# Reordering the output-projection matmuls, with small moves of one reduce chunk and one conv centre-tap step in the unit schedule

A Trainium2 kernel in raw Bass, reviewed for correctness before it was run.

## The reference

~~~python
import numpy as np
import jax
import jax.numpy as jnp
def _softmax(x, axis=-1):
    return jax.nn.softmax(x, axis=axis)
def _gelu(x):
    return jax.nn.gelu(x, approximate=True)
def _silu(x):
    return jax.nn.silu(x)
def _sigmoid(x):
    return jax.nn.sigmoid(x)
def _layernorm(x, axis=-1, eps=1e-5):
    m = jnp.mean(x, axis=axis, keepdims=True)
    v = jnp.var(x, axis=axis, keepdims=True)
    return (x - m) / jnp.sqrt(v + eps)
def _scatter_add(tgt, idx, src, axis=0):
    return tgt.at[idx].add(src)
def _segment_sum(src, seg, n):
    return jax.ops.segment_sum(src, seg, n)
kernel_name = 'mk_conv_seq_d1_conv_nchw512_bafcd7'
def setup_inputs(seed: int = 0):
    np.random.seed(seed)
    _w = jnp.asarray
    def _rec_inputs():
        import jax
        import jax.numpy as jnp
        _gk = jax.random.key(seed)
        x = -0.000125 + 0.9999 * jax.random.normal(jax.random.fold_in(_gk, 1), (16, 512, 64, 64), jnp.float32)
        return x
    x = _rec_inputs()
    def _L0_conv_setup():
        import jax, jax.numpy as jnp
        import numpy as np
        from jax import lax
        IN_DIM = 512
        MID = IN_DIM // 2
        HEADS = 8
        B, H, W = (16, 64, 64)
        BN_EPS = 1e-05
        NORM_EPS = 1e-12
        key = jax.random.key(seed)
        ks = jax.random.split(key, 16)
        r = lambda k, shape, s=0.02: jax.random.normal(k, shape, dtype=jnp.float32) * s
        return {'x': jax.random.normal(ks[0], (B, IN_DIM, H, W), dtype=jnp.float32), 'reduce_w': r(ks[1], (MID, IN_DIM)), 'reduce_b': jnp.zeros((MID,), jnp.float32), 'dw_w': r(ks[2], (MID, 1, 3, 3), 0.1), 'dw_b': jnp.zeros((MID,), jnp.float32), 'bn_gamma': jnp.ones((MID,), jnp.float32), 'bn_beta': jnp.zeros((MID,), jnp.float32), 'bn_mean': r(ks[3], (MID,), 0.1), 'bn_var': jnp.ones((MID,), jnp.float32), 'gate_w1': r(ks[4], (MID // 8, MID)), 'gate_b1': jnp.zeros((MID // 8,), jnp.float32), 'gate_w2': r(ks[5], (MID, MID // 8)), 'gate_b2': jnp.zeros((MID,), jnp.float32), 'temperature': jnp.ones((HEADS, 1, 1), jnp.float32), 'post_w': r(ks[6], (IN_DIM, 2 * MID)), 'post_b': jnp.zeros((IN_DIM,), jnp.float32)}
    _L0_conv_all = _L0_conv_setup()
    _L0_conv_in = {k: v for k, v in _L0_conv_all.items() if k in ('reduce_w', 'reduce_b', 'dw_w', 'dw_b', 'bn_gamma', 'bn_beta', 'bn_mean', 'bn_var', 'gate_w1', 'gate_b1', 'gate_w2', 'gate_b2', 'temperature', 'post_w', 'post_b', )}
    del _L0_conv_all
    return {
        "x": x,
        "L0_conv_reduce_w": _L0_conv_in["reduce_w"],
        "L0_conv_reduce_b": _L0_conv_in["reduce_b"],
        "L0_conv_dw_w": _L0_conv_in["dw_w"],
        "L0_conv_dw_b": _L0_conv_in["dw_b"],
        "L0_conv_bn_gamma": _L0_conv_in["bn_gamma"],
        "L0_conv_bn_beta": _L0_conv_in["bn_beta"],
        "L0_conv_bn_mean": _L0_conv_in["bn_mean"],
        "L0_conv_bn_var": _L0_conv_in["bn_var"],
        "L0_conv_gate_w1": _L0_conv_in["gate_w1"],
        "L0_conv_gate_b1": _L0_conv_in["gate_b1"],
        "L0_conv_gate_w2": _L0_conv_in["gate_w2"],
        "L0_conv_gate_b2": _L0_conv_in["gate_b2"],
        "L0_conv_temperature": _L0_conv_in["temperature"],
        "L0_conv_post_w": _L0_conv_in["post_w"],
        "L0_conv_post_b": _L0_conv_in["post_b"],
    }
def reference(x, L0_conv_reduce_w, L0_conv_reduce_b, L0_conv_dw_w, L0_conv_dw_b, L0_conv_bn_gamma, L0_conv_bn_beta, L0_conv_bn_mean, L0_conv_bn_var, L0_conv_gate_w1, L0_conv_gate_b1, L0_conv_gate_w2, L0_conv_gate_b2, L0_conv_temperature, L0_conv_post_w, L0_conv_post_b):
    import jax
    import jax.numpy as jnp
    def _L0_conv_ref(x, reduce_w, reduce_b, dw_w, dw_b, bn_gamma, bn_beta, bn_mean, bn_var, gate_w1, gate_b1, gate_w2, gate_b2, temperature, post_w, post_b):
        import jax, jax.numpy as jnp
        import numpy as np
        from jax import lax
        IN_DIM = 512
        MID = IN_DIM // 2
        HEADS = 8
        B, H, W = (16, 64, 64)
        BN_EPS = 1e-05
        NORM_EPS = 1e-12
        Bsz, C, Hh, Ww = x.shape
        xr = jnp.einsum('bchw,oc->bohw', x, reduce_w) + reduce_b[:, None, None]
        xr = lax.conv_general_dilated(xr, dw_w, (1, 1), 'SAME', feature_group_count=MID, dimension_numbers=('NCHW', 'OIHW', 'NCHW'))
        xr = xr + dw_b[:, None, None]
        inv = bn_gamma / jnp.sqrt(bn_var + BN_EPS)
        xr = (xr - bn_mean[:, None, None]) * inv[:, None, None] + bn_beta[:, None, None]
        xr = jax.nn.relu(xr)
        fft_feat = jnp.fft.fft2(xr, norm='ortho')
        HWn = Hh * Ww
        qkv = fft_feat.reshape(Bsz, HEADS, MID // HEADS, HWn)
        nrm = jnp.sqrt(jnp.sum(jnp.abs(qkv) ** 2, axis=-1, keepdims=True))
        qn = qkv / jnp.maximum(nrm, NORM_EPS)
        attn = jnp.einsum('bhcn,bhdn->bhcd', qn, qn)
        attn = attn * temperature
        attn = jax.nn.softmax(attn.real, axis=-1)
        out = jnp.einsum('bhcd,bhdn->bhcn', attn, qkv.real)
        out = out.reshape(Bsz, MID, Hh, Ww).astype(jnp.complex64)
        out = jnp.fft.ifft2(out, norm='ortho').real
        g = jnp.mean(xr, axis=(-2, -1))
        g = jax.nn.relu(g @ gate_w1.T + gate_b1)
        g = jax.nn.sigmoid(g @ gate_w2.T + gate_b2)
        gated = g[:, :, None, None] * xr
        fwm = jnp.fft.ifft2(fft_feat * jnp.fft.fft2(gated)).real
        fused = jnp.concatenate([out, fwm], axis=1)
        y = jnp.einsum('bchw,oc->bohw', fused, post_w) + post_b[:, None, None] + x
        return y
    def _gn(v, G=32, eps=1e-5):
        B_, C_, H_, W_ = v.shape
        g = v.reshape(B_, G, C_ // G, H_, W_)
        m = jnp.mean(g, axis=(2, 3, 4), keepdims=True)
        s = jnp.var(g, axis=(2, 3, 4), keepdims=True)
        return ((g - m) / jnp.sqrt(s + eps)).reshape(v.shape)
    def _ln_c(v, eps=1e-6):
        m = jnp.mean(v, axis=1, keepdims=True)
        s = jnp.var(v, axis=1, keepdims=True)
        return (v - m) / jnp.sqrt(s + eps)
    def _ln_t(v, eps=1e-5):
        m = jnp.mean(v, axis=-1, keepdims=True)
        s = jnp.var(v, axis=-1, keepdims=True)
        return (v - m) / jnp.sqrt(s + eps)
    def _to_tokens(v):
        B_, C_, H_, W_ = v.shape
        return v.reshape(B_, C_, H_ * W_).transpose(0, 2, 1)
    def _from_tokens(t, like):
        B_, C_, H_, W_ = like.shape
        return t.transpose(0, 2, 1).reshape(B_, C_, H_, W_)
    x = _L0_conv_ref(x, L0_conv_reduce_w, L0_conv_reduce_b, L0_conv_dw_w, L0_conv_dw_b, L0_conv_bn_gamma, L0_conv_bn_beta, L0_conv_bn_mean, L0_conv_bn_var, L0_conv_gate_w1, L0_conv_gate_b1, L0_conv_gate_w2, L0_conv_gate_b2, L0_conv_temperature, L0_conv_post_w, L0_conv_post_b)
    return x
_drawn_inputs = setup_inputs
def setup_inputs(seed=0):
    import zlib
    import numpy as np
    out = dict(_drawn_inputs(seed))
    spreads = {'L0_conv_reduce_b': (0.0, 0.1),
     'L0_conv_dw_b': (0.0, 0.1),
     'L0_conv_bn_gamma': (1.0, 0.2),
     'L0_conv_bn_beta': (0.0, 0.1),
     'L0_conv_bn_var': (1.0, 0.2),
     'L0_conv_gate_b1': (0.0, 0.8),
     'L0_conv_gate_b2': (0.0, 0.481),
     'L0_conv_temperature': (1.0, 0.6),
     'L0_conv_post_b': (0.0, 0.1)}
    factors = {'L0_conv_reduce_w': 6.675, 'L0_conv_gate_w1': 8.0, 'L0_conv_gate_w2': 8.0}
    for name, (base, spread) in spreads.items():
        noise = np.random.default_rng([zlib.crc32(name.encode()), seed]).standard_normal(out[name].shape)
        drawn = base * np.exp(spread * noise) if base else spread * noise
        out[name] = jnp.asarray(drawn.astype(out[name].dtype))
    for name, factor in factors.items():
        out[name] = (out[name] * factor).astype(out[name].dtype)
    return out
~~~

## The kernel before

This version passed the check below.

Parts that the change does not touch are left out, as marked.

~~~python
from contextlib import ExitStack
import numpy as np
import concourse.bass as bass
from concourse import mybir
F32 = mybir.dt.float32
F32R = mybir.dt.float32r
ALU = mybir.AluOpType
ACT = mybir.ActivationFunctionType
AX_X = mybir.AxisListType.X
P = 128
S = 64
CH = 512
NCH = S * S // CH
BN_EPS = 1e-5
NORM_EPS = 1e-12
TAPS = [0, 1, 2, 3, 5, 6, 7, 8]
CONV_ROWS = 16
NCONV = S // CONV_ROWS
CONV_OPS = len(TAPS) * 2
CONV_EARLY = 16
CONV_PER_POST = [4, 3]
TSLOTS = 4
PSLOTS = 3
def fourier_matrices():
# ... lines 25 to 38 left out
    d2s = lane.reshape(P, P)
    d3 = np.block([[c, s], [-s, c]])
    back = np.stack([2 * c[:32, :], -2 * s[:32, :]], axis=1)
    back[0, 0, :], back[0, 1, :] = 1 / 8, alt
    unlane = np.zeros((2, S, 2, S))
    for r in range(2):
        unlane[0, 32 * r:32 * r + 32, r, :] = back[:, 0, :]
        unlane[1, 32 * r:32 * r + 32, r, :] = back[:, 1, :]
    d3s = unlane.reshape(P, P)
    d4 = np.einsum("krw,ab->krabw", back, eye2).reshape(P, P)
    return np.stack([d1, d2, d2s, d3, d3s, d4], axis=1).astype(np.float32)
D1, D2, D2S, D3, D3S, D4 = range(6)
def conv_before(p):
    return min(CONV_EARLY + sum(CONV_PER_POST[n % 2] for n in range(p)), CONV_OPS * NCONV)
def unit_order(with_next):
    order = [("CS", 0), ("T1", 0), ("R1", 0)]
    next_chunk = 0
    def reduce_next():
        nonlocal next_chunk
        if with_next:
            order.append(("A", next_chunk))
        next_chunk += 1
    for i in range(1, 8):
        order.append(("T1", i))
        order.append(("D1", i - 1))
        if i % 4 < 3:
            order.append(("R1", i))
        if i in (2, 4, 6):
            reduce_next()
    order += [("D1", 7)]
    for j in range(8 + 3):
        if j < 8:
            order.append(("T2", j))
        if 1 <= j < 9:
            order.append(("D2", j - 1))
        if 2 <= j < 10:
            order.append(("T3", j - 2))
        if 3 <= j:
            order.append(("D3", j - 3))
        if j in (1, 3, 6, 8):
            reduce_next()
    order += [("W", 0), ("T4", 0), ("T4", 1)]
    reduce_next()
    order += [("D4", 0)]
    for i in range(8):
        if 1 <= i < 7:
            order.append(("T4", i + 1))
        order.append(("P0", i))
        if i + 1 < 8:
            order.append(("D4", i + 1))
        order.append(("P1", i))
    assert next_chunk == NCH
    return order
def build(nc, x, reduce_wt, dw, channel, bias_out, gate_w1t, gate_b1, gate_w2t, post_wt, fourier, identity, out):
    B = x.shape[0]
    KT = x.shape[1] // P
    CT = reduce_wt.shape[2] // P
    HG = gate_w1t.shape[2]
    order, order_last = unit_order(True), unit_order(False)
    PRE = NCH
    PER = len(order)
    assert PER % PSLOTS == 0
    place = {u: n for n, u in enumerate(order)}
    place_last = {u: n for n, u in enumerate(order_last)}
    transposed = {u: n for n, u in enumerate([u for u in order if u[0] in ("T1", "R1", "T2", "T3", "T4")])}
    used_by = {"T1": "D1", "R1": "D1", "T2": "D2", "T3": "D3", "T4": "D4"}
    made = list(transposed)
    for n, u in enumerate(made):
        if n >= TSLOTS:
            v = made[n - TSLOTS]
            for pl in (place, place_last):
                assert pl[(used_by[v[0]], v[1])] < pl[u]
    with ExitStack() as ctx:
        def sb(name, shape, dt=F32):
            return ctx.enter_context(nc.sbuf_tensor(name, shape, dt))
        def psum(name, shape):
            return ctx.enter_context(nc.psum_tensor(name, shape, F32))
        def sem(name):
            return ctx.enter_context(nc.semaphore(name))
        padded = sb("padded", [P, CT, S + 2, S + 2])
        xr = sb("xr", [P, CT, S + 1, S])
        EW = (S // 2 + 1) * S + 2
        eh = sb("eh", [P, CT, EW], F32R)
        el = sb("el", [P, CT, EW], F32R)
        Y = sb("Y", [P, CT, S, S])
        wrh = sb("wrh", [P, KT, CT * P], F32R)
        wrl = sb("wrl", [P, KT, CT * P], F32R)
        pw1 = sb("pw1", [P, CT, KT * P])
        pwh = sb("pwh", [P, CT, KT * P], F32R)
        pwl = sb("pwl", [P, CT, KT * P], F32R)
        wah = sb("wah", [P, CT, KT * P], F32R)
        wal = sb("wal", [P, CT, KT * P], F32R)
# ... lines 131 to 133 left out
        tt = sb("tt", [P, TSLOTS, 1024])
        fxh = sb("fxh", [P, 2 * CT, CH], F32R)
        fxl = sb("fxl", [P, 2 * CT, CH], F32R)
        packed = sb("packed", [P, 2, 2])
        Z = sb("Z", [P, 8, 3, S])
        xs = sb("xs", [P, 2, KT, CH])
        edge = sb("edge", [P, CT, S // 2])
        z0 = sb("z0", [P, KT, S // 2])
# ... lines 142 to 175 left out
        pw_raw = tt[:, 1].rearrange("p (t n) -> p t n", t=CT)
        pslot = psum("pslot", [P, PSLOTS, 1024])
        pgram = psum("pgram", [P, 512])
        psmall = psum("psmall", [P, 512])
# ... lines 180 to 216 left out
        def position(u, b, last):
            return PRE + (place_last if last else place)[u] + PER * b
        def slot(u, last):
            return (PRE + (place_last if last else place)[u]) % PSLOTS
        def wait_filled(eng, u, b, last=False):
            eng.wait_ge(filled, position(u, b, last) + 1)
        def wait_emptied(eng, u, b, last=False):
            n = PRE + (place_last if last else place)[u]
            eng.wait_ge(emptied[n % PSLOTS], n // PSLOTS + 1 + (PER // PSLOTS) * b)
        block = ctx.enter_context(nc.Block())
# ... lines 227 to 232 left out
        SMALL_STEPS = {}
        SMALL_NAMES = ["tot", "tsq", "nmaxed", "rn", "rnt", "rdiag0", "rdiag", "edge0", "edge1", "gplus", "gate",
                       "scores", "nmax", "rsum", "attn"]
        SMALL_WEIGHTS = [1, 1, 1, 1, 1, 1, 1, 1, 1, 1, 1, 19, 1, 1, 8]
# ... lines 237 to 240 left out
        SMALL_PER = at
        def small_at(name, b):
            return SMALL_STEPS[name] + SMALL_PER * b
        E_PER = 2 * 3 * CT
        MIRRORED_PER = 5 * CT
        def mirrored_at(i):
            return MIRRORED_PER // CT * (i // 4) + (2, 3, 5)[i % 4]
        XS_PER = 16 * (NCH // 2)
        RES_PER = 32 * (NCH // 2)
        @block.sync
        def _(sp):
            for dst, src in ((wr_raw, reduce_wt), (dw_sb[:], dw), (cv[:], channel), (po_b[:], bias_out),
                             (g1_sb[:], gate_w1t), (g2_sb[:], gate_w2t), (gb1[:], gate_b1),
                             (pw1[:], post_wt[:, 0:CT]), (pw_raw, post_wt[:, CT:2 * CT]),
                             (dft[:], fourier), (ident[:], identity)):
                sp.dma_start(dst, src).then_inc(consts_in, 16)
            def pixels(t, b, start, n):
                return t[b].rearrange("(t p) h w -> p t (h w)", p=P)[:, :, start:start + n]
            def load_x(b, k):
                sp.dma_start(xs[:, k % 2], pixels(x, b, CH * k, CH)).then_inc(xs_full[k % 2], 16)
            HALF = CH // 2
            LOWER = S * S // 2
# ... lines 263 to 273 left out
            def batch(b, last, more):
                if not last:
                    for k in range(2, NCH):
                        sp.wait_ge(x_low, k - 1 + NCH * (b + 1))
# ... lines 278 to 301 left out
            with sp.Fori(0, B - 2) as b:
                batch(b, False, True)
            batch(B - 2, False, False)
            for k in range(2):
                for half in range(2):
                    load_res(B - 1, k, half)
            batch(B - 1, True, False)
        @block.gpsimd
        def _(pool):
# ... lines 311 to 315 left out
        def _(pe):
            pe.wait_ge(consts_in, 16 * 11)
            pe.wait_ge(cleared, 4)
            def split_product(dst, w, v, first=True, last=True):
                for n, (a, c) in enumerate(((0, 0), (0, 1), (1, 0))):
                    mm = nc.tensor.matmul(dst, w[a], v[c], start=first and n == 0, stop=last and n == 2,
                                          skip_group_check=True)
                return mm
            def reduce_chunk(k, slot_k, x_count):
                pe.wait_ge(x_low, x_count)
                for m in range(CT):
                    for t in range(KT):
                        cols = slice(P * m, P * (m + 1))
                        mm = split_product(pslot[:, slot_k, CH * m:CH * (m + 1)], (wrh[:, t, cols], wrl[:, t, cols]),
                                           (fxh[:, t, :], fxl[:, t, :]), t == 0, t == KT - 1)
                mm.then_inc(filled, 1)
            pe.wait_ge(prep_act, 3)
            pe.wait_ge(prep_dve, 6)
            for k in range(NCH):
                if k >= PSLOTS:
                    pe.wait_ge(emptied[k % PSLOTS], k // PSLOTS)
                reduce_chunk(k, k % PSLOTS, k + 1)
            def rows_of(image, ct, row, n):
                return image[:, ct].rearrange("p h w -> p (h w)")[:, S * row:S * (row + n)]
            def batch(b, last):
                pl = place_last if last else place
                def begin(u, *sources):
                    n = PRE + pl[u]
                    need = {n % PSLOTS: n // PSLOTS}
# ... lines 345 to 347 left out
                    for k in sorted(need):
                        pe.wait_ge(emptied[k], need[k] + (PER // PSLOTS) * b)
                    return n % PSLOTS
                def transposes(u, part, tiles=8, sources=()):
                    k = begin(u, *sources)
                    for n in range(tiles):
                        t = nc.tensor.transpose(pslot[:, k, P * n:P * (n + 1)], part(n), ident[:])
                    t.then_inc(filled, 1)
                def transform(u, source, matrix, more=None):
                    ts = transposed[source] % TSLOTS
                    k = begin(u, source)
                    for n in range(8):
                        dst, m = pslot[:, k, P * n:P * (n + 1)], dft[:, matrix(n), :]
                        if u[0] == "D4":
                            dst = pslot[:, k, CH * (n // 4):CH * (n // 4 + 1)].rearrange(
                                "p (a g w) -> p a g w", a=2, g=4)[:, :, n % 4, :]
                            m = m.rearrange("p (a w) -> p a w", a=2)
                        mm = nc.tensor.matmul(dst, tt[:, ts, P * n:P * (n + 1)], m, start=(n % 4 == 0), stop=True,
                                              skip_group_check=True)
                    if more is not None:
                        mm = more(mm)
                    mm.then_inc(filled, 1)
                for u in (order_last if last else order):
                    kind, i = u
                    ct, q = i // 4, i % 4
                    if kind == "A":
                        reduce_chunk(i, begin(u), i + 1 + NCH * (b + 1))
                    elif kind == "CS":
                        pe.wait_ge(small, small_at("tot", b))
                        for t in range(CT):
                            mm = nc.tensor.matmul(psmall[0:HG, 0:1], g1_sb[:, t, :], tot[:, t:t + 1],
                                                  start=(t == 0), stop=(t == CT - 1))
                        mm.then_inc(gate_mm, 1)
                        pe.wait_ge(small, small_at("rdiag", b))
                        k = begin(u)
                        mm = nc.tensor.matmul(pslot[:, k, 0:CT * P], ones[:], rdiag[:].rearrange("p a b -> p (a b)"),
                                              start=True, stop=True)
                        mm.then_inc(filled, 1)
                    elif kind == "T1":
                        if i == 0:
                            pe.wait_ge(relu_done, NCONV * CT * (b + 1))
                        transposes(u, lambda n: rows_of(xr, ct, 16 * q + 2 * n, 2))
                    elif kind == "R1":
                        pe.wait_ge(e_sum, 2 * (3 * ct + q + 1) + E_PER * b)
                        transposes(u, lambda n: tt[:, transposed[u] % TSLOTS, P * n:P * (n + 1)], 8 if q < 2 else 1)
                    elif kind == "D1":
                        def gram(mm):
                            if q < 3:
                                pe.wait_ge(mirrored, mirrored_at(i) + MIRRORED_PER * b)
                                ta, tb = transposed[("T1", i)] % TSLOTS, transposed[("R1", i)] % TSLOTS
                                rows = slice(0, P if q < 2 else S)
                                for n in range(8 if q < 2 else 1):
                                    mm = nc.tensor.matmul(pgram[:, P * ct:P * (ct + 1)], tt[rows, ta, P * n:P * (n + 1)],
                                                          tt[rows, tb, P * n:P * (n + 1)], start=(i == 0 and n == 0),
                                                          stop=(q == 2), skip_group_check=True)
                            return mm
                        transform(u, ("T1", i), lambda n: D1, gram)
                    elif kind == "T2":
                        transposes(u, lambda n: rows_of(Y, ct, 16 * q + 2 * n, 2), sources=[("D1", 4 * ct + 3)])
                        if i == 1:
                            pe.wait_ge(hid_ready, b + 1)
                            for t in range(CT):
                                mm = nc.tensor.matmul(psmall[:, 1 + t:2 + t], g2_sb[:, P * t:P * (t + 1)], hid[:],
                                                      start=True, stop=True)
                            mm.then_inc(gate_mm, 1)
                    elif kind == "D2":
                        transform(u, ("T2", i), lambda n: D2S if q == 0 and n == 0 else D2)
                    elif kind == "T3":
                        if q == 0:
                            pe.wait_ge(z_re, ct + 1 + CT * b)
                        pe.wait_ge(z_done, i + 1 + 8 * b)
                        transposes(u, lambda n: Z[:, n, 1:3].rearrange("p r k -> p (r k)"))
                    elif kind == "D3":
                        transform(u, ("T3", i), lambda n: D3S if q == 0 and n == 0 else D3)
                    elif kind == "W":
                        pe.wait_ge(small, small_at("attn", b))
                        k = begin(u)
                        for t in range(CT):
                            mm = nc.tensor.matmul(pslot[:, k, 512 * t:512 * t + KT * P], attn[:, t, :],
                                                  pw1[:, t, :], start=True, stop=True)
                        mm.then_inc(filled, 1)
                    elif kind == "T4":
                        transposes(u, lambda n: Y[:, n // 4].rearrange("p k h -> p (k h)")[:, 4 * i + n % 4::32],
                                   sources=[("D3", 7)])
                    elif kind == "D4":
                        transform(u, ("T4", i), lambda n: D4)
                    else:
                        half = int(kind[1])
                        if i == 0 and half == 0:
                            wait_emptied(pe, ("W", 0), b, last)
                            pe.wait_ge(edge_ready, b + 1)
                            for o in range(KT):
                                for t in range(CT):
                                    for w in (wah, wal):
                                        mm = nc.tensor.matmul(psmall[:, 128 + 32 * o:160 + 32 * o],
                                                              w[:, t, P * o:P * (o + 1)].bitcast(F32), edge[:, t, :],
                                                              start=(t == 0 and w is wah), stop=(t == 1 and w is wal))
                            mm.then_inc(edge_mm, 1)
                            pe.wait_ge(e_low, 3 * CT * (b + 1))
                        k = begin(u, ("D4", i), ("W", 0))
                        for m in range(2):
                            o = 2 * half + m
                            dst = pslot[:, k, CH * m:CH * (m + 1)]
                            cols = slice(P * o, P * (o + 1))
                            for t in range(CT):
                                split_product(dst, (pwh[:, t, cols], pwl[:, t, cols]),
                                              (fxh[:, CT * (i % 2) + t, :], fxl[:, CT * (i % 2) + t, :]),
                                              first=(t == 0), last=False)
                            for t in range(CT):
                                w = (wah[:, t, cols], wal[:, t, cols])
                                split_product(dst[:, 0:CH // 2], w, [part[:, t, 4 * S * i:4 * S * (i + 1)] for part in (eh, el)],
                                              first=False, last=(t == CT - 1))
                                top = S * (S // 2 - 4 * i) + S
                                v = [part[:, t, top:top - CH // 2:-1] for part in (eh, el)]
                                mm = split_product(dst[:, CH // 2:CH], w, v, first=False, last=(t == CT - 1))
                        mm.then_inc(filled, 1)
            with pe.Fori(0, B - 1) as b:
                batch(b, False)
            batch(B - 1, True)
        @block.scalar
        def _(act):
            act.wait_ge(consts_in, 16 * 11)
            act.wait_ge(prep_dve, 1)
            nc.scalar.activation(t_b[:], t_a[:], ACT.Sqrt).then_inc(prep_act, 1)
            nc.scalar.activation(wrh[:], wr_raw, ACT.Copy).then_inc(prep_act, 1)
            nc.scalar.activation(pwh[:], pw_raw, ACT.Copy).then_inc(prep_act, 1)
            act.wait_ge(cleared, 4)
            def split_high(k, full_count, count):
                if count:
                    act.wait_ge(filled, count)
                act.wait_ge(xs_full[k % 2], full_count)
                nc.scalar.activation(fxh[:], xs[:, k % 2], ACT.Copy).then_inc(x_high, 1)
            def pad_chunk(k, slot_k):
                for m in range(CT):
                    a = nc.scalar.activation(
                        padded[:, m, 1 + 8 * k:9 + 8 * k, 1:S + 1],
                        pslot[:, slot_k, CH * m:CH * (m + 1)].rearrange("p (h w) -> p h w", w=S),
                        ACT.Identity, bias=cv[:, REDUCE_B, m:m + 1])
                a.then_inc(emptied[slot_k], 1)
            def centre(j):
                for t in range(CT):
                    nc.scalar.activation(conv_out(t, j), conv_view(t, j, 4), ACT.Copy,
                                         scale=dw_sb[:, t, 4:5]).then_inc(centred, 1)
            def relu(j, base):
                act.wait_ge(tapped, CONV_OPS * (j + 1) + base)
                for t in range(CT):
                    nc.scalar.activation(conv_out(t, j), conv_out(t, j), ACT.Relu, scale=bn_s[:, t:t + 1],
                                         bias=bn_b[:, t:t + 1], accum_out=sums[:, t, j:j + 1]).then_inc(relu_done, 1)
            def squares(j, base):
                act.wait_ge(relu_done, CT * (j + 1) + base)
                for t in range(CT):
                    for half in range(2):
                        n = 2 * (CT * j + t) + half
                        if not (isinstance(base, int) and base + n == 0):
                            act.wait_ge(stats, n + 2 * base)
                        r = CONV_ROWS * j + 8 * half
                        nc.scalar.activation(pgram[:].rearrange("p (h w) -> p h w", w=S), xr[:, t, r:r + 8, :],
                                             ACT.Square, accum_out=ssq[:, t, 2 * j + half:2 * j + half + 1]).then_inc(stats, 1)
            for k in range(NCH):
                split_high(k, 16 * (k // 2 + 1), k)
                act.wait_ge(filled, k + 1)
                pad_chunk(k, k % PSLOTS)
                act.wait_ge(emptied[k % PSLOTS], k // PSLOTS + 1)
                if k % 2 == 1:
                    centre(k // 2)
            act.wait_ge(prep_dve, 4)
            for j in range(NCONV):
                relu(j, 0)
                squares(j, 0)
            def batch(b, last):
                wait = lambda u: wait_filled(act, u, b, last)
                done_taps = CONV_OPS * NCONV * (b + 1)
                done_relu = NCONV * CT * (b + 1)
                relu_at = [next(p for p in range(2 * NCH) if conv_before(p) >= CONV_OPS * (j + 1))
                           for j in range(NCONV)]
                def copy_tile(u):
                    k = slot(u, last)
                    nc.scalar.activation(tt[:, transposed[u] % TSLOTS, :], pslot[:, k, :],
                                         ACT.Copy).then_inc(emptied[k], 1)
                def split_next(k):
                    if not last and k < NCH:
                        position_before = position(("A", k - 1), b, last) + 1 if k else None
                        if k:
                            act.wait_ge(filled, position_before)
                        act.wait_ge(xs_full[k % 2], 16 * (k // 2 + 1) + XS_PER * (b + 1))
                        nc.scalar.activation(fxh[:], xs[:, k % 2], ACT.Copy).then_inc(x_high, 1)
                for u in (order_last if last else order):
                    kind, i = u
                    ct, q = i // 4, i % 4
                    if kind in ("CS", "T3", "R1"):
                        if kind == "R1":
                            at, n = (1024 * q, 1024) if q < 2 else (2048, S + 2)
                            blk = 3 * ct + q
                            act.wait_ge(e_sum, 2 * (blk + 1) + E_PER * b)
                            nc.scalar.activation(eh[:, ct, at:at + n], tt[:, transposed[u] % TSLOTS, 0:n],
                                                 ACT.Copy).then_inc(e_high, 1)
                            if i == 1:
                                split_next(0)
                        if kind == "CS":
                            act.wait_ge(small, small_at("tsq", b))
                            nc.scalar.activation(nrm[:], tsq[:], ACT.Sqrt).then_inc(nrm_ready, 1)
                            act.wait_ge(gate_mm, 1 + 2 * b)
                            nc.scalar.activation(hid[:], psmall[0:HG, 0:1], ACT.Relu, bias=gb1[:],
                                                 scale=1.0 / (S * S)).then_inc(hid_ready, 1)
                        continue
                    if kind in ("P0", "P1"):
                        p = 2 * i + int(kind[1])
                        if p == 0:
                            act.wait_ge(edge_mm, b + 1)
                            nc.scalar.activation(z0[:].rearrange("p a b -> p (a b)"), psmall[:, 128:256],
                                                 ACT.Copy).then_inc(edge_out, 1)
                        for j in range(NCONV):
                            if not last and p == relu_at[j]:
                                relu(j, done_taps)
                                squares(j, done_relu)
                        continue
                    wait(u)
                    k = slot(u, last)
                    if kind in ("T1", "T2", "T4"):
                        copy_tile(u)
                    elif kind == "A":
                        pad_chunk(i, k)
                        split_next(i + 1)
                        if i in (3, 4, 6, 7):
                            wait_emptied(act, ("A", i), b)
                            if i == 3:
                                wait_emptied(act, ("A", 2), b)
                                centre(0)
                            elif i == 4:
                                centre(1)
                            elif i == 6:
                                wait_emptied(act, ("A", 5), b)
                                wait_emptied(act, ("A", 4), b)
                                centre(2)
                            else:
                                centre(3)
                    elif kind == "D1":
                        dst = Y[:, ct, :, 16 * q:16 * q + 16].rearrange("p k (n a) -> p k n a", a=2)
                        src = pslot[:, k, :].rearrange("p (n k a) -> p k n a", n=8, a=2)
                        nc.scalar.activation(dst, src, ACT.Copy).then_inc(emptied[k], 1)
                    elif kind == "D2":
                        v = pslot[:, k, :].rearrange("p (n r k) -> p n r k", n=8, r=2)
                        if i >= 1:
                            wait(("T3", i - 1))
                        nc.scalar.activation(Z[:, :, 0:2, :], v, ACT.Copy).then_inc(emptied[k], 1)
                        wait_emptied(act, u, b, last)
                        if q == 0:
                            nc.scalar.activation(packed[:], Z[:, 0, 0:2, 0:S:32], ACT.Square).then_inc(packed_sq, 1)
                            act.wait_ge(packed_sq, ct + 1 + CT * b)
                        act.wait_ge(z_im, i + 1 + 8 * b)
                        nc.scalar.activation(Z[:, :, 0:2, :], Z[:, :, 0:2, :], ACT.Square).then_inc(sq_ready, 1)
                        if i == 1:
                            act.wait_ge(gate_mm, 2 + 2 * b)
                            for t in range(CT):
                                a = nc.scalar.activation(gexp[:, t:t + 1], psmall[:, 1 + t:2 + t], ACT.Exp,
                                                         scale=-1.0, bias=ng_b2[:, t:t + 1])
                            a.then_inc(gexp_ready, 1)
                        if i == 3:
                            act.wait_ge(small, small_at("nmax", b))
                            for t in range(CT):
                                a = nc.scalar.activation(expd[:, t, :], scores[:, t, :], ACT.Exp,
                                                         bias=nmax[:, t:t + 1], accum_out=esum[:, t:t + 1])
                                a.then_inc(exp_ready, 1)
                    elif kind == "D3":
                        dst = Y[:, ct, 16 * q:16 * q + 16, :].rearrange("p k h -> p (k h)")
                        nc.scalar.activation(dst, pslot[:, k, :], ACT.Copy).then_inc(emptied[k], 1)
                    elif kind == "W":
                        nc.scalar.activation(wah[:].rearrange("p a b -> p (a b)"), pslot[:, k, :], ACT.Copy,
                                             scale=0.5).then_inc(w_high, 1)
                    elif kind == "D4":
                        if i == 0:
                            act.wait_ge(small, small_at("gate", b))
                        for t in range(CT):
                            a = nc.scalar.activation(
                                fxh[:, CT * (i % 2) + t, :], pslot[:, k, CH * t:CH * (t + 1)],
                                ACT.Copy, scale=gate[:, t:t + 1])
                        a.then_inc(f_high, 1)
            with act.Fori(0, B - 1) as b:
                batch(b, False)
            batch(B - 1, True)
        @block.vector
        def _(dve):
# ... lines 630 to 642 left out
            nc.vector.tensor_tensor(wrl[:], wr_raw, wrh[:].bitcast(F32), ALU.subtract).then_inc(prep_dve, 1)
            nc.vector.tensor_tensor(pwl[:], pw_raw, pwh[:].bitcast(F32), ALU.subtract).then_inc(prep_dve, 1)
            def split_low(k, count):
                dve.wait_ge(x_high, count)
                nc.vector.tensor_tensor(fxl[:], xs[:, k % 2], fxh[:].bitcast(F32), ALU.subtract).then_inc(x_low, 1)
            def conv_step(n, base, centre_base, chunks=None):
                j, tap, t = n // CONV_OPS, TAPS[n % CONV_OPS // CT], n % CT
                if n % CONV_OPS == 0:
                    dve.wait_ge(centred, CT * (j + 1) + centre_base)
                    if chunks is not None:
                        c = min(2 * j + 2, NCH - 1)
                        dve.wait_ge(emptied[c % PSLOTS], c // PSLOTS + 1)
# ... lines 655 to 665 left out
            def batch(b, last):
# ... lines 667 to 671 left out
                def step(ins, name=None, wait_for=True):
                    count[0] += 1
                    ins.then_inc(small, 1)
                    if name is not None:
                        assert SMALL_STEPS[name] == count[0], (name, count[0])
                    if wait_for:
                        dve.wait_ge(small, count[0] + SMALL_PER * b)
                def e_block(blk, b):
# ... lines 680 to 684 left out
                    t, r = blk // 3, 16 * (blk % 3)
                    n = 16 if r < 32 else 2
                    dst = tt[:, transposed[u] % TSLOTS, 0:S * n].rearrange("p (h w) -> p h w", w=S)
                    top = S - r
                    nc.vector.tensor_tensor(dst[:, :, 1:S], xr[:, t, r:r + n, 1:S],
                                            xr[:, t, top:top - n:-1, S - 1:0:-1], ALU.add).then_inc(e_sum, 1)
                    nc.vector.tensor_tensor(dst[:, :, 0], xr[:, t, r:r + n, 0],
                                            xr[:, t, top:top - n:-1, 0], ALU.add).then_inc(e_sum, 1)
                def conv_early(n):
                    if last:
                        return
                    for _ in range(n):
                        if early[0] < CONV_EARLY:
                            conv_step(early[0], conv_base, centre_base)
                            early[0] += 1
                for u in (order_last if last else order):
                    kind, i = u
                    ct, q = i // 4, i % 4
                    k = slot(u, last)
                    if kind == "A":
                        if i + 1 < NCH:
                            wait(u)
                            split_low(i + 1, i + 2 + NCH * (b + 1))
                    elif kind == "CS":
                        dve.wait_ge(stats, 2 * NCONV * CT * (b + 1))
                        step(nc.vector.tensor_reduce(tot[:], sums[:], AX_X, ALU.add), "tot")
# ... lines 711 to 721 left out
                        nc.vector.tensor_copy(cscale[:].rearrange("p a b -> p (a b)"),
                                              pslot[:, k, 0:CT * P]).then_inc(emptied[k], 1)
                    elif kind == "R1":
                        blk = 3 * ct + q
                        at, n = (1024 * q, 1024) if q < 2 else (2048, S + 2)
                        ta, tb = transposed[("T1", i)] % TSLOTS, transposed[u] % TSLOTS
                        dve.wait_ge(e_high, blk + 1 + 3 * CT * b)
# ... lines 729 to 732 left out
                        wait_emptied(dve, ("T1", i), b, last)
                        rows, cols = (slice(0, P), slice(0, 1024)) if q < 2 else (slice(0, S), slice(0, P))
                        nc.vector.tensor_tensor(tt[rows, tb, cols], pslot[rows, k, cols], tt[rows, ta, cols],
                                                ALU.subtract).then_inc(mirrored, 1)
                        base = MIRRORED_PER // CT * ct + (0, 2, 3)[q]
# ... lines 738 to 742 left out
                        if blk + 1 < 3 * CT:
                            e_block(blk + 1, b)
                        if i == 1 and not last:
                            split_low(0, 1 + NCH * (b + 1))
                        if i == 6:
# ... lines 748 to 754 left out
                    elif kind == "D2":
# ... lines 756 to 788 left out
                        if i == 4:
                            dve.wait_ge(exp_ready, 2 * (b + 1))
                            step(nc.vector.reciprocal(rsum[:], esum[:]), "rsum")
                            for t in range(CT):
                                for g in range(4):
                                    rows = slice(32 * g, 32 * g + 32)
                                    step(nc.vector.tensor_scalar(attn[rows, t, 32 * g:32 * g + 32], expd[rows, t, :],
                                                                 rsum[rows, t:t + 1], None, ALU.mult), wait_for=False)
                    elif kind == "T3":
                        wait(u)
                        nc.vector.tensor_copy(tt[:, transposed[u] % TSLOTS, :], pslot[:, k, :]).then_inc(emptied[k], 1)
                        conv_early(2 if i == 7 else 1)
                    elif kind == "W":
# ... lines 802 to 841 left out
_VECTORS = ["reduce_b", "dw_b", "bn_gamma", "bn_beta", "bn_mean", "bn_var", "gate_b2"]
def kernel(**inputs):
# ... lines 844 to 867 left out
    for name, v in layout.items():
        v = np.ascontiguousarray(v)
        arrays[f"in_{name}"] = v
        args[name] = nc.dram_tensor(f"in_{name}", v.shape, mybir.dt.from_np(v.dtype), kind="ExternalInput").ap()
    out = nc.dram_tensor("out_y", a["x"].shape, F32, kind="ExternalOutput").ap()
# ... lines 873 to 876 left out
~~~

## The change

In each output unit (`P0`/`P1`) the products of the attention weights with the even image need only `W` and `eh`/`el`. They are therefore issued before the gated-spectrum products, so the PE works while ACT and DVE are still evacuating and splitting `D4`. The wait on `D4` moves from `begin` to just before the `fxh`/`fxl` products. Reduce chunk 6 moves one step later in the T3/D3 pipeline, and the centre tap of the last conv block moves from chunk 7's evacuation to the first output unit, so that ACT reaches `D4` sooner.

~~~diff
--- before.py
+++ after.py
@@ -74,9 +74,9 @@
         if 2 <= j < 10:
             order.append(("T3", j - 2))
         if 3 <= j:
             order.append(("D3", j - 3))
-        if j in (1, 3, 6, 8):
+        if j in (1, 3, 6, 9):
             reduce_next()
     order += [("W", 0), ("T4", 0), ("T4", 1)]
     reduce_next()
     order += [("D4", 0)]
@@ -443,24 +443,25 @@
                                                               w[:, t, P * o:P * (o + 1)].bitcast(F32), edge[:, t, :],
                                                               start=(t == 0 and w is wah), stop=(t == 1 and w is wal))
                             mm.then_inc(edge_mm, 1)
                             pe.wait_ge(e_low, 3 * CT * (b + 1))
-                        k = begin(u, ("D4", i), ("W", 0))
-                        for m in range(2):
-                            o = 2 * half + m
-                            dst = pslot[:, k, CH * m:CH * (m + 1)]
-                            cols = slice(P * o, P * (o + 1))
-                            for t in range(CT):
-                                split_product(dst, (pwh[:, t, cols], pwl[:, t, cols]),
-                                              (fxh[:, CT * (i % 2) + t, :], fxl[:, CT * (i % 2) + t, :]),
-                                              first=(t == 0), last=False)
+                        k = begin(u, ("W", 0))
+                        banks = [(pslot[:, k, CH * m:CH * (m + 1)], slice(P * (2 * half + m), P * (2 * half + m + 1)))
+                                 for m in range(2)]
+                        for dst, cols in banks:
                             for t in range(CT):
                                 w = (wah[:, t, cols], wal[:, t, cols])
                                 split_product(dst[:, 0:CH // 2], w, [part[:, t, 4 * S * i:4 * S * (i + 1)] for part in (eh, el)],
-                                              first=False, last=(t == CT - 1))
+                                              first=(t == 0), last=False)
                                 top = S * (S // 2 - 4 * i) + S
                                 v = [part[:, t, top:top - CH // 2:-1] for part in (eh, el)]
-                                mm = split_product(dst[:, CH // 2:CH], w, v, first=False, last=(t == CT - 1))
+                                split_product(dst[:, CH // 2:CH], w, v, first=False, last=False)
+                        wait_emptied(pe, ("D4", i), b, last)
+                        for dst, cols in banks:
+                            for t in range(CT):
+                                mm = split_product(dst, (pwh[:, t, cols], pwl[:, t, cols]),
+                                                   (fxh[:, CT * (i % 2) + t, :], fxl[:, CT * (i % 2) + t, :]),
+                                                   first=False, last=(t == CT - 1))
                         mm.then_inc(filled, 1)
             with pe.Fori(0, B - 1) as b:
                 batch(b, False)
             batch(B - 1, True)
@@ -555,8 +556,11 @@
                         if p == 0:
                             act.wait_ge(edge_mm, b + 1)
                             nc.scalar.activation(z0[:].rearrange("p a b -> p (a b)"), psmall[:, 128:256],
                                                  ACT.Copy).then_inc(edge_out, 1)
+                            if not last:
+                                wait_emptied(act, ("A", 7), b)
+                                centre(3)
                         for j in range(NCONV):
                             if not last and p == relu_at[j]:
                                 relu(j, done_taps)
                                 squares(j, done_relu)
@@ -567,21 +571,19 @@
                         copy_tile(u)
                     elif kind == "A":
                         pad_chunk(i, k)
                         split_next(i + 1)
-                        if i in (3, 4, 6, 7):
+                        if i in (3, 4, 6):
                             wait_emptied(act, ("A", i), b)
                             if i == 3:
                                 wait_emptied(act, ("A", 2), b)
                                 centre(0)
                             elif i == 4:
                                 centre(1)
-                            elif i == 6:
+                            else:
                                 wait_emptied(act, ("A", 5), b)
                                 wait_emptied(act, ("A", 4), b)
                                 centre(2)
-                            else:
-                                centre(3)
                     elif kind == "D1":
                         dst = Y[:, ct, :, 16 * q:16 * q + 16].rearrange("p k (n a) -> p k n a", a=2)
                         src = pslot[:, k, :].rearrange("p (n k a) -> p k n a", n=8, a=2)
                         nc.scalar.activation(dst, src, ACT.Copy).then_inc(emptied[k], 1)
~~~

## The check

The check is the build for the chip, then a run in the instruction-level simulator with its race detector on. The run must end, and the outputs must be finite and agree with the reference within bounds. The ways it can end:

A. it passes
B. a data race: two accesses to the same memory (SBUF, PSUM or DRAM) that nothing orders, a PSUM bank conflict among them
C. a semaphore race: a wait that different increments can meet, or an increment or clear that is not ordered with a wait and can change what the wait sees
D. deadlock or hang: instructions wait on each other for ever, whether the build finds the cycle, the simulator stops, or the run times out
E. NaN or inf turns up in an output or on the way
F. wrong values: finite, but they differ from the reference by more than the check allows
G. a read of memory that was never written or still holds another tile's data, or an access out of bounds
H. the build refuses the kernel: no space, an operand or instruction that the hardware rules do not allow, or a check of the builder such as low-precision accumulation
I. the chip stops the program with an error

## The review, before the run

**PSUM accumulation in P (highest risk).** The old code opened each bank with a full 512-column product. Now the opener is `dst[:, 0:CH // 2]` with `first=(t == 0)`. The right half's first product has `first=False`.
- Each `dst` is `pslot[:, k, CH*m:CH*(m+1)]`, 512 fp32, exactly one 2 KiB bank, and M is 128, so all four quadrants are covered.
- By the Trainium skill's page "PSUM — Partial Sum Buffer", a start flag clears the written bits of the whole bank. The right half's first product therefore overwrites and later ones add.
- For t=1, `first` is False, so no second start wipes the left half. The final full-width products all have `first=False` and add to both halves.
- `transform` already relies on this with `start=(n % 4 == 0)` over 128-column pieces, and `skip_group_check=True` is set in `split_product`.

**Operands of the early products.** `wah`/`wal` are ordered by `begin(u, ("W", 0))`. `eh`/`el` are ordered by `pe.wait_ge(e_low, 3 * CT * (b + 1))` in the first P unit, and later units follow in PE order. Nothing that moved ahead reads `fxh`/`fxl`.

**`fxh`/`fxl`.** `wait_emptied(pe, ("D4", i), b, last)` precedes every read of them in the output units and is the same condition `begin` used to impose. ACT overwrites a half only after `D4` i+2 is filled, and the PE reaches that after `P1` i. `filled` is still incremented by the last product of the second bank.

**Unit places.** The chunk count is 3 + 4 + 1 = 8, so the assert holds. `PER` stays 96, divisible by 3. Only three places change: T3 7 = 58, D3 6 = 59, A6 = 60. `order_last` has no A, so it is identical. The relative order of transposes is unchanged, and their users still precede reuse of each `tt` slot.

**Slots with n = 8 + place.**
- T3 7 is n=66, slot 0, after D2 7.
- D3 6 is n=67, slot 1, after T3 6.
- A6 is n=68, slot 2, after D3 5.
- D3 7 follows T3 7, W follows D3 6, T4 0 follows A6, and A7 (n=73) follows W.
- Each predecessor is emptied by work earlier in its engine's order, so no cycle appears. W's begin waits for D3 6 and T4 0 waits for D3 7, so T4 sees all of `Y`.

**P0 0 against D4 0.** P0 0 is n=75, slot 0, and waits for T4 1. D4 0 is n=74, slot 2, with target 25 + 32b. The PE writes slot 0 while ACT and DVE read slot 2, which is in different banks. Evacuating D4 0 needs nothing from P0 0, so the late wait cannot deadlock.

**Chunk 6 stream.** Before A6, DVE has split chunk 6 at A5. At A6, ACT waits for `filled` before rewriting `fxh`, and DVE waits for the unit before rewriting `fxl`. A7's `x_low` target is met at DVE's A6, ahead of W. The load of chunk 7 needs only `x_low` from chunk 5.

**`centre(2)`.** It still waits for A6, A5 and A4, on slots 2, 1 and 0.

**`centre(3)`.** It waits for A7 (slot 1, 25 + 32b). That count cannot be overtaken, because D4 1, the next user of the slot, needs a later ACT step. It reads padded rows 49–64, from chunks 6 and 7; A6 was already waited for. Moving it later only loosens the write-after-read on `xr`. `if not last` matches the absence of A in the last batch.

**`centred` counts.** Increments remain 8 per batch, in order j=0..3. DVE reaches step 48 at p=9, since `conv_before(9)` = 48. ACT issues `centre(3)` at p=0, and its waits there (`edge_mm` and its own pad) do not depend on those steps. `relu(0)` still needs only the 16 early taps.

**Numerics.** The products are the same in a different fp32 summation order, which is negligible.

Least trusted: the right half of each bank, opened without its own start. The whole-bank clear closes it.

A 89%, B 3%, C 1%, D 2%, E 0.5%, F 3%, G 0.5%, H 0.5%, I 0.5%
Forecast: A

## The result

The version passed the check.

## An earlier try

An earlier version of this change gave wrong values:

~~~text
output 0 (16, 512, 64, 64): relative error 2.244e-02 (under 2e-2 is asked for); farthest at (2, 207, 28, 24): 2.0688300132751465 for 2.4498143196105957
~~~

From that version to this one:

~~~diff
--- before.py
+++ after.py
@@ -69,19 +69,19 @@
     for j in range(8 + 3):
         if j < 8:
             order.append(("T2", j))
         if 1 <= j < 9:
             order.append(("D2", j - 1))
         if 2 <= j < 10:
             order.append(("T3", j - 2))
         if 3 <= j:
             order.append(("D3", j - 3))
-        if j in (1, 3, 6, 8):
+        if j in (1, 3, 6, 9):
             reduce_next()
     order += [("W", 0), ("T4", 0), ("T4", 1)]
     reduce_next()
     order += [("D4", 0)]
     for i in range(8):
         if 1 <= i < 7:
             order.append(("T4", i + 1))
         order.append(("P0", i))
         if i + 1 < 8:
@@ -448,19 +448,19 @@
                         banks = [(pslot[:, k, CH * m:CH * (m + 1)], slice(P * (2 * half + m), P * (2 * half + m + 1)))
                                  for m in range(2)]
                         for dst, cols in banks:
                             for t in range(CT):
                                 w = (wah[:, t, cols], wal[:, t, cols])
                                 split_product(dst[:, 0:CH // 2], w, [part[:, t, 4 * S * i:4 * S * (i + 1)] for part in (eh, el)],
                                               first=(t == 0), last=False)
                                 top = S * (S // 2 - 4 * i) + S
                                 v = [part[:, t, top:top - CH // 2:-1] for part in (eh, el)]
-                                split_product(dst[:, CH // 2:CH], w, v, first=(t == 0), last=False)
+                                split_product(dst[:, CH // 2:CH], w, v, first=False, last=False)
                         wait_emptied(pe, ("D4", i), b, last)
                         for dst, cols in banks:
                             for t in range(CT):
                                 mm = split_product(dst, (pwh[:, t, cols], pwl[:, t, cols]),
                                                    (fxh[:, CT * (i % 2) + t, :], fxl[:, CT * (i % 2) + t, :]),
                                                    first=False, last=(t == CT - 1))
                         mm.then_inc(filled, 1)
             with pe.Fori(0, B - 1) as b:
                 batch(b, False)
~~~

## Which parts matter

Each of these was run through the same check:

- the change without its part at lines 78 to 78 (from `if j in (1, 3, 6, 8):`) of the kernel before: passed the check
- the change without its part at lines 459 to 462 (from `first=False, last=(t == CT - 1))`) of the kernel before: gave wrong values ("output 0 (16, 512, 64, 64): relative error 4.470e+00 (under 2e-2 is asked for); farthest at (4, 385, 54, 15): 685.6265258789062 for -2.872401714324951")
- the change without its part at lines 559 to 559 (from `for j in range(NCONV):`) of the kernel before: deadlocked ("DeadlockException: Deadlock detected! / simulate(): machine quiescent with 22 timeline(s) still parked — deadlock: /   core 0 I-2384: parked on DeviceAcquire { device: Engine { engine: PE, component: WAIT_STAGE }, role: OTHER, parts: DeviceParts { mask: 65535, mode: 0 } }")

## Why

The check passed. Two places carry most of the risk: the accumulation flags and the moved centre tap.

**One start per bank.** Each `dst` is 512 fp32 columns, which is one whole PSUM bank. The group is now opened by a product that covers only the left 256 columns, with `first=(t == 0)`. The right half begins with `split_product(dst[:, CH // 2:CH], w, v, first=False, last=False)`.

The Trainium skill's page "PSUM — Partial Sum Buffer" says that a start flag clears the written bits of the whole bank for the quadrants written, and leaves the data alone. A product without the flag overwrites where the bit is clear and adds where it is set. So the one start also prepares the right half. Its first product overwrites, and everything later adds.

The earlier try shows the slip. It gave the right half its own `first=(t == 0)`. The issue order in a bank is left t=0, right t=0, left t=1, right t=1. The right half's start cleared the bits that left t=0 had just set. Left t=1 then overwrote, and the three left products of t=0 were lost.

Nothing raised an error; the relative error was 2.244e-02 against 2e-2. The farthest point is at row 28. The left half of output i holds rows 4i to 4i+3, so row 28 belongs to the left half at i = 7, which fits.

The earlier try also had chunk 6 at `j in (1, 3, 6, 8)`. The change without its part at line 78 has that same placement and passed. By the printed diffs, only the flag then separates the failure from a pass. The move of chunk 6 is neither the cure nor required for correctness.

**No start, or a missing term.** The run without the part at lines 459 to 462 gave a relative error of 4.470e+00. By the printed hunk it leaves `first=False` on the left half, so no product of the output unit carries a start. It also appears to drop the `pwh`/`pwl` products and the `D4` wait. Stale slot contents added into the sum would explain 685.6, but this run does not separate the causes.

**The centre tap of the last conv block.** `centred` rises by CT = 2 per `centre` call, and four calls per batch make 8. The change deletes `centre(3)` from the A branch and adds it at `p == 0`. With only the deletion, a batch makes 6.

In code order, the waiter is `dve.wait_ge(centred, CT * (j + 1) + centre_base)` at conv step 48. The ACT call that would release it no longer exists. That run deadlocked. The message names a parked PE, which fits slots that a stuck DVE no longer empties; this chain is inferred.

In its new place the call formed no cycle in the run that passed. It waits for `edge_mm`, which the PE signals before the products of the first output unit. It also waits for A7's slot, which ACT itself released earlier. `if not last` is needed because the last order has no A units.

**The later `D4` wait.** `wait_emptied(pe, ("D4", i), b, last)` still precedes every read of `fxh`/`fxl` in the output units. The products moved ahead of it read only `wah`/`wal`, covered by `begin(u, ("W", 0))`, and `eh`/`el`, covered by the `e_low` wait. D4 0 is n=74 in slot 2 and P0 0 is n=75 in slot 0, so there the early PE writes use other banks than the evacuation reads. For i from 1 to 6, `P0` i stands three places after `D4` i and takes its slot, so `begin` already waits until `D4` i is emptied; at i = 7 the distance is two and the slots differ again. Placing that wait after the `fxh` products would have let those of `P0` 0 and `P0` 7 read early; not run.

**Not settled.** No run shows whether the reordering is faster, or whether `centre(3)` had to move.

## On a chip

The bank-wide clear on which the single start rests is given as measured on trn2 in the skill page "PSUM — Partial Sum Buffer", so the accumulation should hold on a chip. By the slots, the PE can work ahead of its `D4` wait in `P0` 0 and `P0` 7 alone; how much time that saves rests on nothing shown.

## The review in hindsight

The forecast was right, and the deciding step was the right one: each `dst` was counted as exactly one bank, the start was taken to clear the whole bank, and so "The right half's first product therefore overwrites and later ones add." The earlier try differs from a passing variant in just that flag. The place named as least trusted was where the earlier try had failed.

The count for `centre(3)` was also the right check: "Increments remain 8 per batch, in order j=0..3." The run without the added call, with 6 increments, deadlocked.

One real gap: the deadlock argument for the later wait was made only for the first unit, "Evacuating D4 0 needs nothing from P0 0". For i from 1 to 6 `begin` still waits for `D4` i through the shared slot, but the same should have been argued for i = 7, where `D4` 7 stands ahead of `P1` 6 and `P0` 7 in the order and the slots differ. The conclusion held. The review's remarks on when DVE runs its conv steps could only be partly checked, since those lines are left out.

## What to carry to other kernels

When a PSUM group is reordered so that a part-width product comes first, check that each bank and quadrant gets one start, on the first product issued there. With `skip_group_check=True`, as in `split_product`, a second start on other columns of the same bank and quadrant silently discards partial sums still being built, and the error can land only slightly above the bound. When an instruction that feeds a semaphore is moved, recount the increments per trip against the waits: the deletion without its matching insertion ended in a deadlock.
